# A change to a kernel

A Trainium2 kernel in Tile. Each change is traced through the code before it is run; then its result is given, and at the end why.

## The inputs

From the reference program:

~~~python
kernel_name = 'mk_seq_preln_d1_jaxref_r8_09df77'
_drawn_inputs = setup_inputs
def setup_inputs(seed: int=0):
    np.random.seed(seed)
    _w = jnp.asarray
    def _L0_attn_setup():
        import jax, jax.numpy as jnp
        import numpy as np
        HIDDEN = 512
        HEADS = 32
        D_K = HIDDEN // HEADS
        key = jax.random.key(seed)
        ks = jax.random.split(key, 5)
        scale = 1.0 / np.sqrt(HIDDEN)
        x = jax.random.normal(ks[0], (2, 256, HIDDEN), dtype=jnp.float32)
        w_q = jax.random.uniform(ks[1], (HIDDEN, HIDDEN), jnp.float32, -scale, scale)
        w_k = jax.random.uniform(ks[2], (HIDDEN, HIDDEN), jnp.float32, -scale, scale)
        w_v = jax.random.uniform(ks[3], (HIDDEN, HIDDEN), jnp.float32, -scale, scale)
        w_o = jax.random.uniform(ks[4], (HIDDEN, HIDDEN), jnp.float32, -scale, scale)
        return {'x': x, 'w_q': w_q, 'w_k': w_k, 'w_v': w_v, 'w_o': w_o}
    _L0_attn_in = _L0_attn_setup()
    def _L0_ffn_setup():
        import jax, jax.numpy as jnp
        import numpy as np
        import math
        SQRT7 = math.sqrt(7.0)
        EPS = 1e-05
        def int4_quant(x):
            beta = jnp.mean(jnp.abs(x), axis=-1, keepdims=True)
            x_q = jnp.clip(jnp.round(x * SQRT7 / (beta + EPS)), -8, 7)
            return x_q * (beta * SQRT7) / SQRT7
        def int8_quant(x):
            gamma = jnp.max(jnp.abs(x), axis=-1, keepdims=True)
            x_q = jnp.clip(jnp.round(x * 127.0 / (gamma + EPS)), -128, 127)
            return x_q * gamma / 127.0
        def bitlinear(x, w, scale):
            w_mean = jnp.mean(jnp.abs(w))
            w_q = jnp.clip(jnp.round(w / (w_mean + EPS)), -1.0, 1.0)
            w_eff = w_q * w_mean * scale
            return jnp.einsum('...i,oi->...o', x, w_eff)
        key = jax.random.key(seed)
        ks = jax.random.split(key, 4)
        H, I = (512, 1376)
        B, S = (2, 256)
        x = jax.random.normal(ks[0], (B, S, H), dtype=jnp.float32)
        w_gate = jax.random.uniform(ks[1], (I, H), jnp.float32, -1.0, 1.0) / np.sqrt(H)
        w_up = jax.random.uniform(ks[2], (I, H), jnp.float32, -1.0, 1.0) / np.sqrt(H)
        w_down = jax.random.uniform(ks[3], (H, I), jnp.float32, -1.0, 1.0) / np.sqrt(I)
        ones = jnp.ones((1,), jnp.float32)
        return {'x': x, 'w_gate': w_gate, 'w_up': w_up, 'w_down': w_down, 's_gate': ones, 's_up': ones, 's_down': ones}
    _L0_ffn_in = _L0_ffn_setup()
    _d = {'L0_attn_x': _L0_attn_in['x'], 'L0_attn_w_q': _L0_attn_in['w_q'], 'L0_attn_w_k': _L0_attn_in['w_k'], 'L0_attn_w_v': _L0_attn_in['w_v'], 'L0_attn_w_o': _L0_attn_in['w_o'], 'L0_ffn_w_gate': _L0_ffn_in['w_gate'], 'L0_ffn_w_up': _L0_ffn_in['w_up'], 'L0_ffn_w_down': _L0_ffn_in['w_down'], 'L0_ffn_s_gate': _L0_ffn_in['s_gate'], 'L0_ffn_s_up': _L0_ffn_in['s_up'], 'L0_ffn_s_down': _L0_ffn_in['s_down']}
    _x0 = _d['L0_attn_x']
    _d['L0_attn_x'] = jax.random.normal(jax.random.fold_in(jax.random.key(seed), 1), (2, 1024, 512), dtype=_x0.dtype)
    del _x0
    return _d
def setup_inputs(seed=0):
    import zlib
    import numpy as np
    out = dict(_drawn_inputs(seed))
    spreads = {}
    factors = {}
    for name, (base, spread) in spreads.items():
        noise = np.random.default_rng([zlib.crc32(name.encode()), seed]).standard_normal(out[name].shape)
        drawn = base * np.exp(spread * noise) if base else spread * noise
        out[name] = jnp.asarray(drawn.astype(out[name].dtype))
    for name, factor in factors.items():
        out[name] = (out[name] * factor).astype(out[name].dtype)
    return out
~~~

## The kernel

This version passes the check below. Parts that the changes do not touch are left out, as marked.

~~~python
import math
from collections import deque
from contextlib import ExitStack
import concourse.bass as bass
import concourse.tile as tile
from concourse import mybir
from concourse._compat import with_exitstack
from concourse.masks import make_identity
F32 = mybir.dt.float32
F32R = mybir.dt.float32r
BF16 = mybir.dt.bfloat16
FP8 = mybir.dt.float8e4
I32 = mybir.dt.int32
AF = mybir.ActivationFunctionType
ALU = mybir.AluOpType
AX = mybir.AxisListType
PSUM = bass.MemoryType.PSUM
DRAM = bass.MemoryType.DRAM
P = 128
SQRT7 = math.sqrt(7.0)
EPS = 1e-5
MAGIC = 1.5 * 2.0**23
RSQRT_SEED = 0x5F3759DF
SWAP16 = list(range(16, 32)) + list(range(16))
class Fillers:
    URGENT = 16
    WIDTH = {"proj": 4, "norm": 2, "ffn": 10, "back": 99}
    def __init__(self):
        self.now = self.slot = 0
        self.tasks = {kind: [] for kind in self.WIDTH}
        self.done = set()
        self.scores = 0
        self.held = []
        self.kind = "o"
    def add(self, name, gen, after=(), kind="proj", due=1e9):
        self.tasks[kind].append(
            {
                "name": name, "gen": gen, "after": set(after), "wake": 0, "take": False, "kind": "",
                "short": False, "due": due, "list": kind, "begun": False,
            }
        )
        self.tasks[kind].sort(key=lambda t: t["due"])
    def _bank(self):
        self.held = [x for x in self.held if x[1] is None or x[1] > self.now]
        kinds = [k for k, _ in self.held]
        if "o" not in kinds:
            return "o"
        return "s" if kinds.count("s") < self.scores else ""
    def _ready(self, task):
        if task["wake"] > self.now or not task["after"] <= self.done:
            return False
        return not task["take"] or self._bank()
    def _step(self, task):
        task["begun"] = True
        if task["take"]:
# ... lines 56 to 76 left out
    def _candidates(self):
        proj, norm, ffn = (self.tasks[k][: self.WIDTH[k]] for k in ("proj", "norm", "ffn"))
        urgent = [t for t in proj if t["due"] - self.slot < self.URGENT]
        return urgent + norm + ffn + proj[len(urgent) :]
    def urgent(self):
        return any(t["due"] - self.slot < self.URGENT for t in self.tasks["proj"])
    def left(self):
        return any(self.tasks.values())
    def _back(self):
        for task in list(self.tasks["back"]):
            if self._ready(task):
                self._step(task)
        for kind in ("proj", "norm"):
            for task in self.tasks[kind][: self.WIDTH[kind]]:
                if not task["begun"] and self._ready(task):
                    self._step(task)
    def run(self, budget, short=False):
        self._back()
        while budget > 0:
            task = next((t for t in self._candidates() if self._ready(t) and t["short"] >= short), None)
            if task is None:
                break
            budget -= self._step(task)
        self.now += 1
        return budget
    def turn(self):
        self._back()
        for task in self._candidates():
            while task in self.tasks[task["list"]] and self._ready(task):
                if self._step(task):
                    break
        self.now += 1
    def ensure(self, *names):
        start = self.now
        while not set(names) <= self.done:
            self.run(1e9)
            assert self.now - start < 400, names
@with_exitstack
# ... lines 115 to 129 left out
):
    nc = tc.nc
    ctx.enter_context(tc.manual_schedule())
    B, S, H = x.shape
    I = wgT.shape[1]
    NT = S // P
    KC = H // P
    NG = H // P
    QB = 512
    NQ = S // QB
    TQ = QB // P
    FC = (I + P - 1) // P
    SCALE = 0.25
    LEAD = 2
    const = ctx.enter_context(tc.tile_pool(name="const", bufs=1))
    sb = ctx.enter_context(tc.tile_pool(name="sb", bufs=1))
    sp = ctx.enter_context(tc.tile_pool(name="sp", bufs=3))
    dram = ctx.enter_context(tc.tile_pool(name="dram", bufs=1, space=DRAM))
    ps_s = ctx.enter_context(tc.tile_pool(name="ps_s", bufs=3, space=PSUM))
    ps_a = ctx.enter_context(tc.tile_pool(name="ps_a", bufs=1, space=PSUM))
    ps_o = ctx.enter_context(tc.tile_pool(name="ps_o", bufs=1, space=PSUM))
    fill = Fillers()
    eye = sb.tile([P, 512], F32, tag="tmp", name="eye", bufs=3)[:, :P]
    make_identity(nc, eye)
    identb = const.tile([P, P], BF16, name="identb")
    nc.vector.tensor_copy(identb, eye)
    identr = const.tile([P, P], F32R, name="identr")
    nc.vector.tensor_copy(identr, eye)
    ident = identr.bitcast(F32)
    onesr = const.tile([P, P], F32R, name="onesr")
# ... lines 160 to 162 left out
    lowrow = const.tile([P, 1], F32, name="lowrow")
# ... lines 164 to 166 left out
    second = const.tile([P, 1], I32, name="second")
# ... lines 168 to 170 left out
    negmagic = const.tile([P, 1], F32, name="negmagic")
    nc.vector.memset(negmagic, -MAGIC)
    mcols = [const.tile([P, TQ, P], F32R, name=f"mcols{k}") for k in range(2)]
    vst = [const.tile([P, 2, 4, 4, 32], F32, name=f"vst{k}") for k in range(1)]
# ... lines 175 to 180 left out
    wscale = [const.tile([P, 1], F32, name=f"wscale{m}") for m in range(3)]
    wg = const.tile([P, KC, I], FP8, name="wg")
    wu = const.tile([P, KC, I], FP8, name="wu")
    wd = const.tile([P, FC, H], FP8, name="wd")
    def wide(name):
        return sb.tile([P, 512], F32, tag="wide", name=name, bufs=2)
    def scores_psum(name):
        return ps_s.tile([P, 2, QB], F32, tag="s", name=name)
    def spare(name, dtype=F32, cols=512):
        if fill.kind == "s":
            return ps_s.tile([P, 2 * cols], dtype, tag="s", name=name)[:, :cols]
        return ps_o.tile([P, cols], dtype, tag="o", name=name)
    def inverse_root(dst, var, k, name):
        a = sp.tile([P, k], F32, tag="ra", name=f"ra_{name}")
        t = sp.tile([P, k], F32, tag="rt", name=f"rt_{name}")
        y = sp.tile([P, k], F32, tag="ry", name=f"ry_{name}")
        nc.vector.tensor_scalar(a, var, EPS, None, ALU.add)
        nc.vector.tensor_scalar(
            t.bitcast(I32), a.bitcast(I32), 1, None, ALU.logical_shift_right
        )
        nc.vector.tensor_scalar(
            y.bitcast(I32), t.bitcast(I32), -1, RSQRT_SEED, ALU.mult, ALU.add
        )
        for i in range(3):
            nc.vector.tensor_tensor(t, y, y, ALU.mult)
            nc.vector.scalar_tensor_tensor(t, t, -0.5, a, ALU.mult, ALU.mult)
            nc.vector.scalar_tensor_tensor(dst if i == 2 else y, t, 1.5, y, ALU.add, ALU.mult)
    xnT = {}
    def norm_inputs(b, half, fast, need=()):
        tiles = range(4 * half, 4 * half + 4)
        xs = {}
        for t in tiles:
            xs[t] = sb.tile([P, H], F32, tag="x", name=f"x_{b}_{t}", bufs=4)
            nc.sync.dma_start(xs[t], x[b, t * P : (t + 1) * P, :])
        yield ("gap", 4)
        mv = sp.tile([P, 4, 2], F32, tag="mv1", name=f"mv1_{b}_{half}")
        for i, t in enumerate(tiles):
            st = sp.tile([P, 6], F32, tag="bn", name=f"bn1_{b}_{t}")
# ... lines 219 to 221 left out
        r = sp.tile([P, 4], F32, tag="rstd1", name=f"rstd1_{b}_{half}")
# ... lines 223 to 225 left out
        xnT[b, half] = sb.tile([P, KC, QB], F32, tag=f"xnT{half}", name=f"xnT{b}_{half}")
# ... lines 227 to 241 left out
    qD = {
        (b, g, h): dram.tile([2, 8 * 32, QB], F32, name=f"qD_{b}_{g}_{h}")
# ... lines 244 to 247 left out
    kD = {(b, g): dram.tile([8 * 32, S], F32, name=f"kD_{b}_{g}") for b in range(B) for g in range(NG)}
    vD = {
        (b, g, s): dram.tile([P, NT, P], F32, name=f"vD_{b}_{g}_{s}")
# ... lines 251 to 254 left out
    wt = {}
    def done(names):
        while not set(names) <= fill.done:
            yield ("gap", 1)
    def proj_weights(ap, g, name):
        w = sb.tile([P, KC, P], F32, tag="w", name=name, bufs=4)
        nc.sync.dma_start(
            w, ap.rearrange("(c p) e -> p c e", p=P)[:, :, g * P : (g + 1) * P]
        )
        return w
    def project_qk(b, g, which, h, have):
# ... lines 266 to 275 left out
        ps = spare(f"ps{name}")
# ... lines 277 to 282 left out
        hi = sb.tile([P, QB], F32R, tag="hi", name=f"hi_{name}", bufs=2)
        lo = sb.tile([P, QB], F32R, tag="lo", name=f"lo_{name}", bufs=2)
        full = sb.tile([P, QB], F32, tag="full", name=f"full_{name}", bufs=1)
# ... lines 286 to 291 left out
        for l, part in enumerate((hi, lo)):
# ... lines 293 to 300 left out
    def doubled(w, s, name):
        d = sb.tile([P, 2, QB], F32, tag="e", name=name, bufs=4)[:, 0, :]
        d = d.rearrange("p (c r a d) -> p c r a d", c=KC, r=4, a=2)
        src = w.rearrange("p c (r s d) -> p c r s d", s=2, d=16)[:, :, :, s, :]
        for a in range(2):
            nc.gpsimd.tensor_copy(d[:, :, :, a, :], src)
        return d.rearrange("p c r a d -> p c (r a d)")
    def first_qk(n, which, h, w):
        b, hq, g, s = steps[n]
        name = f"{'qk'[which]}1_{n}_{h}"
        ps = spare(f"ps{name}")
# ... lines 312 to 315 left out
        if which == 0:
            qst[n] = [sb.tile([P, QB], F32R, tag="qst", name=f"qst_{n}_{l}", bufs=6) for l in range(2)]
# ... lines 318 to 320 left out
        if h == 0:
            kst[n] = sb.tile([P, S], F32R, tag="kst", name=f"kst_{n}", bufs=3)
        hi = sb.tile([P, QB], F32R, tag="hi", name=f"hi_{name}", bufs=2)
# ... lines 324 to 327 left out
    def step_k(n):
        b, _, g, s = steps[n]
        return kD[b, g].rearrange("(r s e) q -> s r e q", r=4, s=2)[s]
    def project_v(b, g, half, have):
        w = proj_weights(wvT, g, f"wv_{b}_{g}_{half}")
        yield ("gap", 4)
        yield from done(have)
        yield ("take",)
        ps = spare(f"psv_{b}_{g}_{half}")
# ... lines 337 to 358 left out
    steps = [
        (b, h, g, s) for b in range(B) for h in range(NQ) for g in range(NG) for s in range(2)
    ]
    kst, qst, vt = {}, {}, {}
    pm, mrow, probs = {}, {}, {}
    def load_k(n):
        kst[n] = sb.tile([P, S], F32R, tag="kst", name=f"kst_{n}", bufs=3)
        nc.sync.dma_start(kst[n].bitcast(F32), step_k(n))
    def load_q(n):
        b, h, g, s = steps[n]
        qst[n] = []
        for l in range(2):
            q = sb.tile([P, QB], F32R, tag="qst", name=f"qst_{n}_{l}", bufs=6)
            rows = qD[b, g, h][l].rearrange("(r s e) q -> s r e q", r=4, s=2)[s]
            nc.sync.dma_start(q.bitcast(F32), rows)
            qst[n].append(q)
    def load_v(n):
        b, h, g, s = steps[n]
        vt[n] = sb.tile([P, NT, 4, 32], F32, tag="v", name=f"v_{n}", bufs=2)
        nc.sync.dma_start(vt[n].rearrange("p t r e -> p (t r e)"), vD[b, g, s].rearrange("p t e -> p (t e)"))
    def max_tile(n, i, j):
        if i == 0 and n not in pm:
            pm[n] = sp.tile([P, TQ, 2, 4], F32, tag="pm", name=f"pm_{n}")
        return scores_psum(f"psm_{n}_{i}_{j}")
    def max_mm(n, i, j, ps, l):
        kh, t = divmod(i, TQ)
        for r in (2 * j, 2 * j + 1):
            rows = slice(32 * r, 32 * r + 32)
            nc.tensor.matmul(
                ps[:, r % 2, :],
                qst[n][l][rows, t * P : (t + 1) * P],
                kst[n][rows, kh * QB : (kh + 1) * QB],
                start=(l == 0),
                stop=(l == 1),
            )
    def max_reduce(n, i, j, ps):
        kh, t = divmod(i, TQ)
        nc.vector.tensor_reduce(pm[n][:, t, kh, 2 * j : 2 * j + 2], ps, AX.X, ALU.max, negate=True)
    def max_parts(n):
        m = sp.tile([P, TQ, 4], F32, tag="m", name=f"m_{n}")
        p = pm.pop(n)
        nc.vector.tensor_tensor(m, p[:, :, 0, :], p[:, :, 1, :], ALU.min)
        cols = mcols[n % 2].rearrange("p t (r c) -> p t r c", r=4)
        nc.vector.tensor_copy(cols[:, :, :, 0], m)
        nc.vector.tensor_tensor(cols[:, :, :, 1], m, cols[:, :, :, 0].bitcast(F32), ALU.subtract)
    def max_rows(n):
        ps = scores_psum(f"psn_{n}")[:, 0, :]
        for t in range(TQ):
            nc.tensor.matmul(
                ps[:, t * P : (t + 1) * P], mcols[n % 2][:, t, :], identr, start=True, stop=True
            )
        mrow[n] = sb.tile([P, QB], F32R, tag="mrow", name=f"mrow_{n}", bufs=2)
        nc.scalar.copy(mrow[n], ps)
    probs = {}
    def exp_mm(n, i, j, ps, l):
        for r in (2 * j, 2 * j + 1):
            rows = slice(32 * r, 32 * r + 32)
            if l < 2:
                left, right = kst[n][rows, i * P : (i + 1) * P], qst[n][l][rows, :]
            else:
                rows = slice(32 * r, 32 * r + 2)
                left, right = onesr[rows, :], mrow[n][rows, :]
            nc.tensor.matmul(ps[:, r % 2, :], left, right, start=(l == 0), stop=(l == 2))
    def exponentials(n, i, j, ps):
        e = sb.tile([P, 2, QB], F32, tag="e", name=f"e_{n}_{i}_{j}", bufs=4)
        nc.scalar.activation(e, ps, AF.Exp, scale=SCALE)
        probs.setdefault((n, i), {})[j] = e
    def scores(exps, maxs):
        es = [(*x, scores_psum(f"pse_{x[0]}_{x[1]}_{x[2]}")) for x in exps]
        ms = [(*x, max_tile(*x)) for x in maxs]
# ... lines 429 to 438 left out
    acc, po, OT = {}, {}, {}
    def weigh_values(n, i):
        if i == 0:
            acc[n] = ps_a.tile([P, QB], F32, tag="a", name=f"pso_{n}")
# ... lines 443 to 451 left out
        if i == NT - 1:
            po[n] = sb.tile([P, QB], F32, tag="po", name=f"po_{n}", bufs=3)
            nc.scalar.copy(po[n], acc[n])
    def normalise(n):
        b, h, g, _ = steps[n]
        p0, p1 = po.pop(n - 1), po.pop(n)
        dD = dram.tile([4, 2, QB], F32, name=f"dD_{n}")
        rD = dram.tile([4, 2, QB], F32, name=f"rD_{n}")
        yield ("gap", 3)
        for s, p in enumerate((p0, p1)):
            nc.sync.dma_start(dD[:, s, :], p[16 * (1 - s) :: 32, :])
        yield ("gap", 3)
        k = 8 * QB // P
        den = sp.tile([P, k], F32, tag="den", name=f"den_{n}", bufs=2)
        nc.sync.dma_start(den, bass.AP(dD.tensor, dD.offset, [[k, P], [1, k]]))
        yield ("gap", 4)
        nc.vector.copy_predicated(p0, second.to_broadcast([P, QB]), p1)
        nc.vector.reciprocal(den, den)
        yield ("gap", 2)
        nc.sync.dma_start(bass.AP(rD.tensor, rD.offset, [[k, P], [1, k]]), den)
        yield ("gap", 3)
        rden = sb.tile([P, QB], F32, tag="rden", name=f"rden_{n}", bufs=1)
        nc.sync.dma_start(
            rden, bass.AP(rD.tensor, rD.offset, [[QB, 8], [0, 16], [1, QB]])
        )
        yield ("gap", 4)
        OT[b, h, g] = sb.tile([P, QB], F32, tag="OT", name=f"OT_{b}_{h}_{g}", bufs=5)
        nc.gpsimd.tensor_tensor(OT[b, h, g], p0, rden, ALU.mult)
    def normalise_last(n):
        b, h, g, _ = steps[n]
        p0, p1 = po.pop(n - 1), po.pop(n)
        den = sb.tile([P, QB], F32, tag="rden", name=f"den_{n}", bufs=1)
        nc.scalar.copy(den, acc.pop(n))
        ot = sb.tile([P, QB], F32, tag="OT", name=f"OT_{b}_{h}_{g}", bufs=5)
        for i in range(TQ):
            cols = slice(i * P, (i + 1) * P)
            nc.vector.copy_predicated(den[:, cols], second.to_broadcast([P, P]), p0[:, cols])
            nc.vector.copy_predicated(p0[:, cols], second.to_broadcast([P, P]), p1[:, cols])
            nc.vector.stream_shuffle(den[:, cols], den[:, cols], SWAP16)
            nc.vector.reciprocal(den[:, cols], den[:, cols])
            nc.vector.tensor_tensor(ot[:, cols], p0[:, cols], den[:, cols], ALU.mult)
        OT[b, h, g] = ot
    wo = []
    def load_wo():
        for g in range(NG):
            t = const.tile([P, H], F32, name=f"wo{g}")
            nc.sync.dma_start(t, woT[g * P : (g + 1) * P, :])
            wo.append(t)
        yield ("gap", 1)
    mats = (
        [
            (ap, [(c, n, P, min(512, I - n)) for c in range(KC) for n in range(0, I, 512)])
            for ap in (wgT, wuT)
        ]
        + [(wdT, [(c, 0, min(P, I - c * P), H) for c in range(FC)])]
    )
    wsum, whalf = {}, {}
    def load_raw(m, i, name):
        ap, parts = mats[m]
        c, n, rows, cols = parts[i]
        t = sb.tile([P, 512], F32, tag="raw", name=f"{name}{m}_{c}_{n}", bufs=4)
        nc.gpsimd.dma_start(t[:rows, :cols], ap[c * P : c * P + rows, n : n + cols])
        return t
    def weight_sums():
        for m in range(3):
            wsum[m] = const.tile([P, 12], F32, name=f"wsum{m}")
            nc.gpsimd.memset(wsum[m], 0.0)
        todo = [(m, i) for m in range(3) for i in range(len(mats[m][1]))]
        raw = deque()
        for k in range(len(todo) + 3):
            if k < len(todo):
                raw.append(load_raw(*todo[k], "raw"))
            if k >= 3:
                m, i = todo[k - 3]
                c, n, rows, cols = mats[m][1][i]
                junk = sb.tile([P, 512], BF16, tag="junk", name=f"junk{m}_{i}", bufs=1)
# ... lines 528 to 534 left out
    def weight_means():
        tot = sp.tile([P, 3], F32, tag="wtot", name="wtot")
# ... lines 537 to 539 left out
        ps = spare("pswm")
        nc.tensor.matmul(ps[:, 0:3], ones, tot, start=True, stop=True)
        mean = sp.tile([P, 3], F32, tag="wmean", name="wmean")
# ... lines 543 to 547 left out
        h = const.tile([P, 3, 2], F32, name="whalf")
# ... lines 549 to 551 left out
    def weight_quant(m):
        h = whalf[0]
        parts = mats[m][1]
        raw = deque(load_raw(m, i, "raws") for i in range(2))
        yield ("gap", 2)
        for i, (c, n, rows, cols) in enumerate(parts):
# ... lines 558 to 560 left out
            low = sb.tile([P, 512], BF16, tag="low", name=f"low{m}_{i}", bufs=2)[:rows, :cols]
# ... lines 562 to 568 left out
    x2, stat = {}, {}
    def until(*what):
        while any(order >= 0 and f"{stage}_{order}" not in fill.done for stage, order in what):
            yield ("gap", 1)
    def output_proj(b, h, tiles):
        k = f"{b}_{h}_{tiles[0]}"
        w = len(tiles)
        xr = {}
        def residual(i):
            t = h * TQ + i
            xr[i] = wide(f"xr_{b}_{t}")
            nc.sync.dma_start(xr[i], x[b, t * P : (t + 1) * P, :])
        residual(tiles[0])
        mv = sp.tile([P, TQ, 2], F32, tag="mv2", name=f"mv2_{k}", bufs=3)[:, :w, :]
        for j, i in enumerate(tiles):
            if j + 1 < w:
                residual(tiles[j + 1])
            yield ("take",)
            ps = spare(f"psy_{b}_{h}_{i}")
            for g in range(NG):
                while (b, h, g) not in OT:
                    yield ("gap", 1)
                nc.tensor.matmul(
                    ps,
                    OT[b, h, g][:, i * P : (i + 1) * P],
                    wo[g],
                    start=(g == 0),
                    stop=(g == NG - 1),
                )
                if g < NG - 1:
                    yield ("pe", 860.0)
            yield from until(("ffn", (b * NQ + h) * TQ + i - 6))
            x2[b, h, i] = sb.tile([P, H], F32, tag="x2", name=f"x2_{b}_{h}_{i}", bufs=6)
            nc.vector.tensor_tensor(x2[b, h, i], ps, xr.pop(i), ALU.add)
            yield ("give",)
            yield ("pe", 860.0)
            st = sp.tile([P, 6], F32, tag="bn", name=f"bn2_{b}_{h}_{i}")
            nc.vector.bn_stats(st, x2[b, h, i])
            nc.vector.bn_aggr(mv[:, j, :], st)
        r, neg, dev, beta, a, c3, cg = (
            sp.tile([P, TQ], F32, tag=tag, name=f"{tag}_{k}", bufs=3)[:, :w]
            for tag in ("rstd2", "neg", "dev", "beta", "a4", "c3", "cg")
        )
        inverse_root(r, mv[:, :, 1], w, f"2_{k}")
        nc.vector.tensor_scalar(neg, mv[:, :, 0], -1.0, None, ALU.mult)
        yield ("gap", 1)
        for j, i in enumerate(tiles):
            junk = sb.tile([P, 512], BF16, tag="junk", name=f"junkx_{b}_{h}_{i}", bufs=1)
            nc.scalar.activation(
                junk, x2[b, h, i], AF.Abs, bias=neg[:, j : j + 1], accum_out=dev[:, j : j + 1]
            )
        yield ("gap", 1)
        nc.vector.scalar_tensor_tensor(beta, dev, 1.0 / H, r, ALU.mult, ALU.mult)
        nc.vector.tensor_scalar(a, beta, EPS, None, ALU.add)
        nc.vector.reciprocal(a, a)
        nc.vector.scalar_tensor_tensor(a, a, SQRT7, r, ALU.mult, ALU.mult)
        nc.vector.tensor_scalar(cg, beta, wscale[0], None, ALU.mult)
        nc.vector.tensor_tensor(cg, cg, cg, ALU.mult)
        nc.vector.scalar_tensor_tensor(c3, beta, wscale[1], cg, ALU.mult, ALU.mult)
        for j, i in enumerate(tiles):
            stat[b, h, i] = (mv[:, j, 0:1], a[:, j : j + 1], c3[:, j : j + 1])
    chunks = [(n, min(512, I - n)) for n in range(0, I, 512)]
    xqT, inter, iq = {}, {}, {}
    def ffn_input(b, h, i, last):
        k = f"{b}_{h}_{i}"
        order = (b * NQ + h) * TQ + i
        yield from until(("input", order - 1), ("product", order - 2))
        mean, a, _ = stat[b, h, i]
        xt = x2[b, h, i]
        xn = sb.tile([P, H], F32, tag="tmp", name=f"xn2_{k}", bufs=3)
# ... lines 639 to 644 left out
        xq = sb.tile([P, H], BF16, tag="xq", name=f"xq_{k}", bufs=1)
# ... lines 646 to 649 left out
        ps = spare(f"psxq_{k}", BF16, 1024)
        for c in range(KC):
            nc.tensor.transpose(ps[:, c * P : (c + 1) * P], xq[:, c * P : (c + 1) * P], identb)
        xqT[order] = sb.tile([P, KC, P], BF16, tag="xqT", name=f"xqT_{k}", bufs=2)
# ... lines 654 to 657 left out
    chunks = [(n, min(512, I - n)) for n in range(0, I, 512)]
    def ffn_product(b, h, i, last):
        k = f"{b}_{h}_{i}"
        order = (b * NQ + h) * TQ + i
        yield from until(("input", order), ("product", order - 1), ("quant", order - 2))
        xT = xqT.pop(order)
        inter[order] = sb.tile([P, I], F32, tag="inter", name=f"inter_{k}", bufs=2)
        g2 = {}
        def product(name, w, n, size):
            ps = spare(name)[:, :size]
            for c in range(KC):
                nc.tensor.matmul(
                    ps, xT[:, c, :], w[:, c, n : n + size], start=(c == 0), stop=(c == KC - 1)
                )
            return ps
        def gate(j):
            n, size = chunks[j]
            yield ("take",)
            ps = product(f"pg_{k}_{n}", wg, n, size)
            g2[j] = sb.tile([P, 512], F32, tag="g2", name=f"g2_{k}_{n}", bufs=2)[:, :size]
            nc.scalar.activation(g2[j], ps, AF.Relu)
            if last:
                nc.scalar.activation(g2[j], g2[j], AF.Square)
            else:
                nc.gpsimd.tensor_tensor(g2[j], g2[j], g2[j], ALU.mult)
            yield ("give",)
            yield ("pe", 900.0)
        def up(j):
            n, size = chunks[j]
            yield ("take",)
            ps = product(f"pu_{k}_{n}", wu, n, size)
            nc.vector.tensor_tensor(inter[order][:, n : n + size], ps, g2.pop(j), ALU.mult)
            yield ("give",)
            yield ("pe", 900.0)
        for f, j in ((gate, 0), (gate, 1), (up, 0), (gate, 2), (up, 1), (up, 2)):
            yield from f(j)
    def ffn_output(b, h, i, last):
        k = f"{b}_{h}_{i}"
        t = h * TQ + i
        order = (b * NQ + h) * TQ + i
        yield from until(("product", order))
        c3 = stat[b, h, i][2]
        v = inter.pop(order)
        gm, d, f, cd = (
            sp.tile([P, 1], F32, tag=s, name=f"{s}_{k}", bufs=4) for s in ("gm", "d8", "f8", "cd")
        )
        nc.vector.tensor_reduce(gm, v, AX.X, ALU.max, apply_absolute_value=True)
# ... lines 705 to 713 left out
        iq = sb.tile([P, I], BF16, tag="iq", name=f"iq_{k}", bufs=2)
        nc.scalar.activation(iq, v, AF.Identity, bias=negmagic)
# ... lines 716 to 718 left out
        iqT = sb.tile([P, FC, P], BF16, tag="iqT", name=f"iqT_{k}", bufs=1)
        for first, end in ((0, 8), (8, FC)):
# ... lines 721 to 736 left out
        yield ("gap", 1)
        yield ("take",)
        py = spare(f"py_{k}")
        for c in range(FC):
            rows = min(P, I - c * P)
            nc.tensor.matmul(
                py, iqT[:rows, c, :], wd[:rows, c, :], start=(c == 0), stop=(c == FC - 1)
            )
            if c in (3, 7):
                yield ("pe", 900.0)
        fill.done.add(f"down_{order}")
        y = sb.tile([P, H], F32, tag="tmp", name=f"y_{k}", bufs=3)
        nc.vector.scalar_tensor_tensor(y, py, cd, x2.pop((b, h, i)), ALU.mult, ALU.add)
        yield ("give",)
        yield ("pe", 700.0)
        yield ("gap", 2)
        nc.sync.dma_start(out[b, t * P : (t + 1) * P, :], y)
    def now(gen):
        for _ in gen:
            pass
    firsts = [norm_inputs(0, half, True) for half in range(2)]
    next(firsts[0])
    wk1 = proj_weights(wkT, 0, "wk1")
    wq1 = proj_weights(wqT, 0, "wq1")
    for k, ap in enumerate((s_gate, s_up, s_down)):
        t = const.tile([P, 1], F32, name=f"scale{k}")
        nc.sync.dma_start(t, ap.partition_broadcast(P))
        s_sb.append(t)
    early = [project_v(0, 0, half, ["ln_0_1"]) for half in range(2)]
    for gen in early:
        next(gen)
    next(firsts[1])
    w2 = {(s, k): doubled(w, s, f"w{'qk'[k]}2_{s}") for s in range(2) for k, w in ((1, wk1), (0, wq1))}
    for _ in range(5):
        next(firsts[0])
    fill.kind = "s"
    now(firsts[0])
    for _ in range(5):
# ... lines 775 to 777 left out
    fill.kind = "o"
    def first(n, *which):
        for k, h in which:
            yield ("take",)
            first_qk(n, k, h, w2[n, k])
            yield ("give",)
            yield ("pe", 3440.0)
    def keep_keys():
        yield ("gap", 2)
        for n in range(2):
            nc.sync.dma_start(step_k(n), kst[n].bitcast(F32))
    def due_k(n):
        return NT * n - 5
    def due_v(n):
        return NT * n + 8
# ... lines 793 to 799 left out
    for half in range(2):
# ... lines 801 to 803 left out
    for b in range(B):
# ... lines 805 to 814 left out
        for g in range(NG):
            n = first_step[b, 0, g]
            if b or g:
                fill.add(f"k_{b}_{g}_0", project_qk(b, g, 1, 0, have[:1]), due=due_k(n))
                fill.add(f"k_{b}_{g}_1", project_qk(b, g, 1, 1, have), [f"k_{b}_{g}_0"], due=due_k(n))
                fill.add(f"q_{b}_{g}_0", project_qk(b, g, 0, 0, have[:1]), due=due_k(n))
                for half in range(2):
                    fill.add(f"v_{b}_{g}_{half}", project_v(b, g, half, [have[half]]), due=due_v(n))
            fill.add(f"q_{b}_{g}_1", project_qk(b, g, 0, 1, have), due=due_k(first_step[b, 1, g]))
    LE = NT + LEAD
    NSTEP = len(steps)
    fill.add("sums", weight_sums(), ["first_1"], "back")
    fill.add("wo", load_wo(), ["sums"], "back")
    fill.add("means", weight_means(), ["sums"], "back")
    for m in range(3):
        fill.add(f"quant{m}", weight_quant(m), [f"quant{m - 1}"] if m else ["means"], "back")
    ffns = deque()
    for b in range(B):
        for h in range(NQ):
            last = b == B - 1 and h == NQ - 1
            ready = [f"norm_{b}_{h}_{g}" for g in range(NG - last)] + ["wo"]
            for tiles in ((0, 1), (2, 3)) if b == B - 1 else (tuple(range(TQ)),):
                name = f"out_{b}_{h}_{tiles[0]}"
                ffns.append((name, output_proj(b, h, tiles), ready, 0))
                for i in tiles:
                    order = (b * NQ + h) * TQ + i
                    quants = [f"quant{m}" for m in range(3)]
                    for stage, gen in (("input", ffn_input), ("product", ffn_product), ("ffn", ffn_output)):
                        after = [name] if stage == "input" else quants
                        due = 3 * order + {"input": 5, "product": 3, "ffn": 1}[stage]
                        ffns.append((f"{stage}_{order}", gen(b, h, i, last), after, due))
    def feed():
        while ffns and set(ffns[0][2]) <= fill.done | {ffns[0][2][0]}:
            name, gen, after, due = ffns.popleft()
            fill.add(name, gen, after, "ffn", due)
    SHARE, MORE = 1300.0, 1800.0
    left = 0.0
    for T in range(LE + NT * NSTEP + 1):
        fill.slot = T
        ne, ie = divmod(T - LE, NT)
        nm, im = divmod(T, NT)
        nw, iw = divmod(T - LE - 1, NT)
        fill.scores = int(T < LE - 1 or T >= NT * NSTEP)
# ... lines 858 to 863 left out
        if (T - 8) % NT == 0 and 0 <= (T - 8) // NT < NSTEP:
# ... lines 865 to 867 left out
            load_v(n)
        if T in (TQ, NT):
            fill.ensure(f"first_{T // NT}")
        if im == 0 and 0 < nm <= NSTEP:
            max_parts(nm - 1)
        exps = [(ne, ie, j) for j in range(2)] if 0 <= ne < NSTEP else []
        maxs = [(nm, im, j) for j in (1, 0)] if nm < NSTEP else []
        mixed = bool(exps and maxs)
        if mixed:
            scores(exps[:1], maxs[:1])
        elif exps:
            scores(exps, [])
        if 0 <= nw < NSTEP:
            weigh_values(nw, iw)
            if iw == NT - 1 and nw % 2 and nw < NSTEP - 1:
                b, h, g, _ = steps[nw]
                fill.add(f"norm_{b}_{h}_{g}", normalise(nw), (), "back")
        feed()
        fill.run(100.0, short=True)
        if mixed:
            scores(exps[1:], maxs[1:])
        elif maxs:
            scores([], maxs)
        if im == 1 and 0 < nm <= NSTEP:
            max_rows(nm - 1)
        share = MORE if fill.urgent() else SHARE
        left = fill.run(min(share + left, share))
    fill.scores = 3
    normalise_last(NSTEP - 1)
    while ffns or fill.left():
        feed()
        fill.turn()
def kernel(
    L0_attn_x,
    L0_attn_w_q,
    L0_attn_w_k,
    L0_attn_w_v,
    L0_attn_w_o,
    L0_ffn_w_gate,
    L0_ffn_w_up,
    L0_ffn_w_down,
    L0_ffn_s_gate,
    L0_ffn_s_up,
    L0_ffn_s_down,
):
    import numpy as np
    import concourse.bacc as bacc
    from concourse.bass_utils import run_bass_kernel_spmd
    given = {
        "x": L0_attn_x,
        "wqT": np.asarray(L0_attn_w_q).T,
        "wkT": np.asarray(L0_attn_w_k).T,
        "wvT": np.asarray(L0_attn_w_v).T,
        "woT": np.asarray(L0_attn_w_o).T,
        "wgT": np.asarray(L0_ffn_w_gate).T,
        "wuT": np.asarray(L0_ffn_w_up).T,
        "wdT": np.asarray(L0_ffn_w_down).T,
        "s_gate": L0_ffn_s_gate,
        "s_up": L0_ffn_s_up,
        "s_down": L0_ffn_s_down,
    }
    nc = bacc.Bacc("TRN2", target_bir_lowering=False, num_devices=1)
    arrays, args = {}, []
    for name, a in given.items():
        a = np.ascontiguousarray(a)
        arrays[f"in_{name}"] = a
        args.append(
            nc.dram_tensor(f"in_{name}", a.shape, mybir.dt.from_np(a.dtype), kind="ExternalInput").ap()
        )
    shape = arrays["in_x"].shape
    args.append(nc.dram_tensor("out", shape, F32, kind="ExternalOutput").ap())
    with tile.TileContext(nc) as tc:
        kernel_body(tc, *args)
    r = run_bass_kernel_spmd(nc, [arrays], core_ids=[0])
    return r.results[0]["out"]
~~~

## The check

Each version is built for the chip and then run in the instruction-level simulator with its race detector on. The run must end, and the outputs must be finite and agree with the reference within bounds. A version can fail by a data race, a semaphore race, a deadlock, NaN or inf, wrong values, a read of memory that it has not written, or a refusal by the build. The simulator fills memory that was never written with NaN and refuses most reads of bytes that still belong to an earlier tile. Tile gives a tile its slot at its first write; tiles of one tag take their slots in the order in which the code first writes them, while other ready work may be reordered; a deadlock over slots is found when the kernel is built. The race detector takes semaphore waits and drains, with what follows from them, as order. Queue order serves between TensorE's matmuls and transposes, except in the row-tile case below; on another engine it does not order a compute instruction's write after an earlier compute instruction's read, whatever the distance. It also counts as data races, when nothing orders them, two engines on one PSUM bank and 32-partition quadrant, reads included; two matmuls from different row tiles of one tiling mode into one bank and quadrant; and two Pool instructions in which different Q7 cores both read or both write the same 16 partitions, the cores being counted from each operand's start partition. A wait on an engine's compute instruction covers its earlier compute instructions. Most reads of SBUF or PSUM bytes last written under another tensor's name are refused, padding included.

## Change 1, to the kernel above

~~~diff
--- before.py
+++ after.py
@@ -111,6 +111,53 @@
         while not set(names) <= self.done:
             self.run(1e9)
             assert self.now - start < 400, names
+class Line:
+    AHEAD = 0.4
+    LAG = {"PE": 0.3, "ACT": 0.15, "DVE": 0.1, "POOL": 0.15}
+    def __init__(self, banks):
+        self.banks = banks
+        self.open = [0.0] * len(banks)
+        self.engine = dict.fromkeys(self.LAG, 0.0)
+        self.events = {}
+        self.tasks = []
+    def add(self, gen, order):
+        self.tasks.append({"gen": gen, "order": order, "ready": 0.0, "want": next(gen), "bank": None})
+    def _start(self, task):
+        engine, _, what = task["want"]
+        after = what.get("after", ())
+        if not all(e in self.events for e in after):
+            return None
+        start = max([task["ready"], self.engine[engine]] + [self.events[e] for e in after])
+        if what.get("bank"):
+            start = max(start, min(self.open))
+        return start
+    def run(self):
+        while self.tasks:
+            found = None
+            for task in self.tasks:
+                start = self._start(task)
+                if start is None:
+                    continue
+                key = start + self.AHEAD * task["order"]
+                if found is None or key < found[0]:
+                    found = (key, start, task)
+            _, start, task = found
+            engine, us, what = task["want"]
+            if what.get("bank"):
+                k = self.open.index(min(self.open))
+                self.open[k] = 1e9
+                task["bank"] = k
+            self.bank = self.banks[task["bank"]] if task["bank"] is not None else None
+            self.engine[engine] = start + us
+            task["ready"] = start + us + self.LAG[engine]
+            if what.get("done"):
+                self.events[what["done"]] = task["ready"]
+            if what.get("free"):
+                self.open[task["bank"]] = task["ready"]
+            try:
+                task["want"] = next(task["gen"])
+            except StopIteration:
+                self.tasks.remove(task)
 @with_exitstack
 def kernel_body(
     ctx: ExitStack,
@@ -477,20 +524,29 @@
         yield ("gap", 4)
         OT[b, h, g] = sb.tile([P, QB], F32, tag="OT", name=f"OT_{b}_{h}_{g}", bufs=5)
         nc.gpsimd.tensor_tensor(OT[b, h, g], p0, rden, ALU.mult)
-    def normalise_last(n):
-        b, h, g, _ = steps[n]
-        p0, p1 = po.pop(n - 1), po.pop(n)
-        den = sb.tile([P, QB], F32, tag="rden", name=f"den_{n}", bufs=1)
-        nc.scalar.copy(den, acc.pop(n))
-        ot = sb.tile([P, QB], F32, tag="OT", name=f"OT_{b}_{h}_{g}", bufs=5)
-        for i in range(TQ):
-            cols = slice(i * P, (i + 1) * P)
-            nc.vector.copy_predicated(den[:, cols], second.to_broadcast([P, P]), p0[:, cols])
-            nc.vector.copy_predicated(p0[:, cols], second.to_broadcast([P, P]), p1[:, cols])
-            nc.vector.stream_shuffle(den[:, cols], den[:, cols], SWAP16)
-            nc.vector.reciprocal(den[:, cols], den[:, cols])
-            nc.vector.tensor_tensor(ot[:, cols], p0[:, cols], den[:, cols], ALU.mult)
-        OT[b, h, g] = ot
+    tokens = {}
+    def divide(ps, s, tiles):
+        ps = ps.rearrange("p (t r e) -> p t r e", r=4, e=32)
+        n = ps.shape[1]
+        r = sp.tile([P, TQ, 4, 1], F32, tag="den", name=f"rtok_{s}_{tiles.start}", bufs=2)[:, :n]
+        nc.vector.reciprocal(r, ps[:, :, :, 16 * (1 - s) : 16 * (1 - s) + 1])
+        nc.vector.tensor_tensor(
+            tokens[0].rearrange("p t (r e) -> p t r e", r=4)[:, tiles, :, 16 * s : 16 * s + 16],
+            ps[:, :, :, 16 * s : 16 * s + 16],
+            r.to_broadcast([P, n, 4, 16]),
+            ALU.mult,
+        )
+    def first_tokens(n):
+        tokens[0] = sb.tile([P, TQ, P], F32, tag="full", name="tokens", bufs=1)
+        p = po.pop(n)
+        yield ("gap", 2)
+        yield ("take",)
+        ps = spare(f"pst_{n}")
+        for t in range(TQ):
+            nc.tensor.transpose(ps[:, t * P : (t + 1) * P], p[:, t * P : (t + 1) * P], ident)
+        divide(ps, 0, slice(0, TQ))
+        yield ("give",)
+        yield ("pe", 900.0)
     wo = []
     def load_wo():
         for g in range(NG):
@@ -751,6 +807,208 @@
         yield ("pe", 700.0)
         yield ("gap", 2)
         nc.sync.dma_start(out[b, t * P : (t + 1) * P, :], y)
+    def partial_output(b, h):
+        xr = {}
+        def residual(i):
+            t = h * TQ + i
+            xr[i] = wide(f"xr_{b}_{t}")
+            nc.sync.dma_start(xr[i], x[b, t * P : (t + 1) * P, :])
+        residual(0)
+        for i in range(TQ):
+            if i + 1 < TQ:
+                residual(i + 1)
+            yield ("take",)
+            ps = spare(f"psy_{b}_{h}_{i}")
+            for g in range(NG - 1):
+                nc.tensor.matmul(
+                    ps, OT[b, h, g][:, i * P : (i + 1) * P], wo[g], start=(g == 0), stop=(g == NG - 2)
+                )
+                if g < NG - 2:
+                    yield ("pe", 860.0)
+            yield from until(("ffn", (b * NQ + h) * TQ + i - 6))
+            x2[b, h, i] = sb.tile([P, H], F32, tag="x2", name=f"x2_{b}_{h}_{i}", bufs=6)
+            nc.vector.tensor_tensor(x2[b, h, i], ps, xr.pop(i), ALU.add)
+            yield ("give",)
+            yield ("pe", 860.0)
+    def the_end(n):
+        b, h, g, _ = steps[n]
+        banks = [ps_s.tile([P, 2, 512], F32, tag="s", name=f"end_{k}")[:, j, :] for k in range(3) for j in range(2)]
+        banks.append(ps_o.tile([P, 512], F32, tag="o", name="end_o"))
+        banks.append(ps_a.tile([P, 512], F32, tag="a", name="end_a"))
+        line = Line(banks)
+        p1 = po.pop(n)
+        ot = sb.tile([P, QB], F32, tag="OT", name=f"OT_{b}_{h}_{g}", bufs=5)
+        stats = sp.tile([P, TQ, 2], F32, tag="mv2", name="mv2_end", bufs=3)
+        names = ("rstd2", "neg", "dev", "beta", "a4", "c3", "cg")
+        r, neg, dev, beta, a, c3, cg = (
+            sp.tile([P, TQ], F32, tag=tag, name=f"{tag}_end", bufs=3) for tag in names
+        )
+        def values(k):
+            tiles = slice(2 * k, 2 * k + 2)
+            cols = [slice(t * P, (t + 1) * P) for t in (2 * k, 2 * k + 1)]
+            yield "PE", 0.6, {"bank": True}
+            ps = line.bank[:, : 2 * P]
+            for j in range(2):
+                nc.tensor.transpose(ps[:, j * P : (j + 1) * P], p1[:, cols[j]], ident)
+            yield "DVE", 0.6, {"free": True}
+            divide(ps, 1, tiles)
+            yield "PE", 0.6, {"bank": True}
+            ps = line.bank[:, : 2 * P]
+            for j in range(2):
+                nc.tensor.transpose(ps[:, j * P : (j + 1) * P], tokens[0][:, 2 * k + j, :], ident)
+            yield "ACT", 0.4, {"free": True, "done": f"ot{k}"}
+            nc.scalar.copy(ot[:, 2 * k * P : 2 * (k + 1) * P], ps)
+        def output(i):
+            yield "PE", 1.8, {"bank": True, "after": (f"ot{i // 2}",)}
+            ps = line.bank
+            xt = x2[b, h, i]
+            nc.tensor.matmul(ps, ident, xt, start=True, stop=False)
+            nc.tensor.matmul(ps, ot[:, i * P : (i + 1) * P], wo[g], start=False, stop=True)
+            yield "ACT", 0.6, {}
+            nc.scalar.copy(xt, ps)
+            yield "DVE", 0.9, {"free": True, "done": f"moments{i}"}
+            st = sp.tile([P, 6], F32, tag="bn", name=f"bn2_end_{i}")
+            nc.vector.bn_stats(st, ps)
+            nc.vector.bn_aggr(stats[:, i, :], st)
+        def scales(k):
+            c = slice(2 * k, 2 * k + 2)
+            yield "DVE", 0.2, {"after": tuple(f"moments{i}" for i in (2 * k, 2 * k + 1)), "done": f"neg{k}"}
+            nc.vector.tensor_scalar(neg[:, c], stats[:, c, 0], -1.0, None, ALU.mult)
+            yield "DVE", 2.5, {"done": f"rstd{k}"}
+            inverse_root(r[:, c], stats[:, c, 1], 2, f"2_end_{k}")
+            yield "DVE", 1.3, {"after": (f"dev{2 * k}", f"dev{2 * k + 1}"), "done": f"scale{k}"}
+            nc.vector.scalar_tensor_tensor(beta[:, c], dev[:, c], 1.0 / H, r[:, c], ALU.mult, ALU.mult)
+            nc.vector.tensor_scalar(a[:, c], beta[:, c], EPS, None, ALU.add)
+            nc.vector.tensor_scalar(cg[:, c], beta[:, c], wscale[0], None, ALU.mult)
+            nc.vector.reciprocal(a[:, c], a[:, c])
+            nc.vector.tensor_tensor(cg[:, c], cg[:, c], cg[:, c], ALU.mult)
+            nc.vector.scalar_tensor_tensor(a[:, c], a[:, c], SQRT7, r[:, c], ALU.mult, ALU.mult)
+            nc.vector.scalar_tensor_tensor(c3[:, c], beta[:, c], wscale[1], cg[:, c], ALU.mult, ALU.mult)
+        def deviation(i):
+            yield "ACT", 0.9, {"after": (f"neg{i // 2}",), "done": f"dev{i}"}
+            junk = sb.tile([P, 512], BF16, tag="junk", name=f"junkx_end_{i}", bufs=1)
+            nc.scalar.activation(
+                junk, x2[b, h, i], AF.Abs, bias=neg[:, i : i + 1], accum_out=dev[:, i : i + 1]
+            )
+        xT, g2, v = {}, {}, {}
+        def inputs(i):
+            mean, scale = stats[:, i, 0:1], a[:, i : i + 1]
+            first = i == 0
+            yield ("DVE", 0.5, {"after": ("scale0",)}) if first else ("POOL", 1.1, {"after": (f"scale{i // 2}",)})
+            xn = sb.tile([P, H], F32, tag="tmp", name=f"xn2_end_{i}", bufs=3)
+            (nc.vector if first else nc.gpsimd).tensor_scalar(xn, x2[b, h, i], mean, scale, ALU.subtract, ALU.mult)
+            yield "DVE", 0.8, {}
+            nc.vector.tensor_scalar(xn, xn, -8.0, 7.0, ALU.max, ALU.min)
+            xq = sb.tile([P, H], BF16, tag="xq", name=f"xq_end_{i}", bufs=1)
+            nc.vector.tensor_scalar(xq, xn, MAGIC, -MAGIC, ALU.add, ALU.add)
+            yield "PE", 0.35, {"bank": True}
+            ps = line.bank.bitcast(BF16)
+            for c in range(KC):
+                nc.tensor.transpose(ps[:, c * P : (c + 1) * P], xq[:, c * P : (c + 1) * P], identb)
+            yield "ACT", 0.5, {"free": True, "done": f"x{i}"}
+            xT[i] = sb.tile([P, KC, P], BF16, tag="xqT", name=f"xqT_end_{i}", bufs=2)
+            nc.scalar.copy(xT[i].rearrange("p c t -> p (c t)"), ps[:, : KC * P])
+            v[i] = sb.tile([P, I], F32, tag="inter", name=f"inter_end_{i}", bufs=2)
+        def product(w, i, n, size):
+            ps = line.bank[:, :size]
+            for c in range(KC):
+                nc.tensor.matmul(
+                    ps, xT[i][:, c, :], w[:, c, n : n + size], start=(c == 0), stop=(c == KC - 1)
+                )
+            return ps
+        def gate(i, j):
+            n, size = chunks[j]
+            yield "PE", 0.0021 * size, {"bank": True, "after": (f"x{i}",)}
+            ps = product(wg, i, n, size)
+            yield "ACT", 0.6, {"free": True}
+            t = sb.tile([P, 2, QB], F32, tag="e", name=f"g2_end_{i}_{j}", bufs=4)[:, 0, :size]
+            nc.scalar.activation(t, ps, AF.Relu)
+            yield "ACT", 0.6, {"done": f"g{i}_{j}"}
+            nc.scalar.activation(t, t, AF.Square)
+            g2[i, j] = t
+        def up(i, j):
+            n, size = chunks[j]
+            behind = (f"q{i - 2}",) if i > 1 else ()
+            yield "PE", 0.0021 * size, {"bank": True, "after": (f"x{i}",)}
+            ps = product(wu, i, n, size)
+            yield "DVE", 0.7, {"free": True, "after": (f"g{i}_{j}",) + behind, "done": f"p{i}_{j}"}
+            nc.vector.tensor_tensor(v[i][:, n : n + size], ps, g2.pop((i, j)), ALU.mult)
+        halves = ((0, 8), (8, FC))
+        iq, iqT = {}, {}
+        def scale_out(i):
+            gm, d, f, cd = (
+                sp.tile([P, 1], F32, tag=t, name=f"{t}_end_{i}", bufs=4) for t in ("gm", "d8", "f8", "cd")
+            )
+            cc = c3[:, i : i + 1]
+            yield "DVE", 1.6, {"after": tuple(f"p{i}_{j}" for j in range(len(chunks)))}
+            nc.vector.tensor_reduce(gm, v[i], AX.X, ALU.max, apply_absolute_value=True)
+            yield "DVE", 0.8, {}
+            nc.vector.tensor_scalar(gm, gm, cc, None, ALU.mult)
+            nc.vector.tensor_scalar(d, gm, EPS, None, ALU.add)
+            nc.vector.tensor_scalar(cd, gm, 1.0 / 127.0, wscale[2], ALU.mult, ALU.mult)
+            nc.vector.reciprocal(d, d)
+            nc.vector.tensor_scalar(f, d, 127.0, cc, ALU.mult, ALU.mult)
+            scale[i] = cd
+            iq[i] = sb.tile([P, I], BF16, tag="iq", name=f"iq_end_{i}", bufs=2)
+            for k, (first, end) in enumerate(halves):
+                cols = slice(first * P, min(end * P, I))
+                yield "DVE", (0.75, 0.3)[k], {"done": f"v{i}_{k}"}
+                nc.vector.tensor_scalar(v[i][:, cols], v[i][:, cols], f, MAGIC, ALU.mult, ALU.add)
+        scale = {}
+        def down_part(i, k):
+            first, end = halves[k]
+            cols = slice(first * P, min(end * P, I))
+            yield "ACT", (1.1, 0.45)[k], {"after": (f"v{i}_{k}",), **({"done": f"q{i}"} if k else {})}
+            nc.scalar.activation(iq[i][:, cols], v[i][:, cols], AF.Identity, bias=negmagic)
+            yield "PE", (0.6, 0.3)[k], {"bank": True}
+            ps = line.bank.bitcast(BF16)
+            for c in range(first, end):
+                rows = min(P, I - c * P)
+                nc.tensor.transpose(
+                    ps[:rows, (c - first) * P : (c - first + 1) * P], iq[i][:, c * P : c * P + rows], identb
+                )
+            yield "ACT", (1.0, 0.6)[k], {"free": True, "done": f"t{i}_{k}"}
+            if k == 0:
+                iqT[i] = sb.tile([P, S], F32, tag="kst", name=f"iqT_end_{i}", bufs=3)[:, : FC * P // 2].bitcast(BF16)
+            full = min(end, I // P)
+            nc.scalar.copy(iqT[i][:, first * P : full * P], ps[:, : (full - first) * P])
+            if full < end:
+                rows = I - full * P
+                nc.scalar.copy(
+                    iqT[i][:rows, full * P : end * P], ps[:rows, (full - first) * P : (end - first) * P]
+                )
+        def down(i):
+            t = h * TQ + i
+            yield "PE", 1.9, {"bank": True, "after": (f"t{i}_0",)}
+            ps = line.bank
+            def part(first, end):
+                for c in range(first, end):
+                    rows = min(P, I - c * P)
+                    nc.tensor.matmul(
+                        ps, iqT[i][:rows, c * P : (c + 1) * P], wd[:rows, c, :], start=(c == 0), stop=(c == FC - 1)
+                    )
+            part(*halves[0])
+            yield "PE", 0.7, {"after": (f"t{i}_1",)}
+            part(*halves[1])
+            yield "DVE", 0.75, {"free": True}
+            y = sb.tile([P, H], F32, tag="wide", name=f"y_end_{i}", bufs=2)
+            nc.vector.scalar_tensor_tensor(y, ps, scale[i], x2.pop((b, h, i)), ALU.mult, ALU.add)
+            nc.sync.dma_start(out[b, t * P : (t + 1) * P, :], y)
+        for k in range(2):
+            line.add(values(k), 2 * k)
+            line.add(scales(k), 2 * k)
+        for i in range(TQ):
+            line.add(output(i), 2 * (i // 2))
+            line.add(deviation(i), 2 * (i // 2))
+            line.add(inputs(i), i)
+            for j in range(len(chunks)):
+                line.add(gate(i, j), i)
+                line.add(up(i, j), i)
+            line.add(scale_out(i), i)
+            for k in range(2):
+                line.add(down_part(i, k), i)
+            line.add(down(i), i)
+        line.run()
     def now(gen):
         for _ in gen:
             pass
@@ -833,6 +1091,9 @@
         for h in range(NQ):
             last = b == B - 1 and h == NQ - 1
             ready = [f"norm_{b}_{h}_{g}" for g in range(NG - last)] + ["wo"]
+            if last:
+                ffns.append((f"part_{b}_{h}", partial_output(b, h), ready, 100))
+                continue
             for tiles in ((0, 1), (2, 3)) if b == B - 1 else (tuple(range(TQ)),):
                 name = f"out_{b}_{h}_{tiles[0]}"
                 ffns.append((name, output_proj(b, h, tiles), ready, 0))
@@ -882,6 +1143,8 @@
             if iw == NT - 1 and nw % 2 and nw < NSTEP - 1:
                 b, h, g, _ = steps[nw]
                 fill.add(f"norm_{b}_{h}_{g}", normalise(nw), (), "back")
+            if iw == NT - 1 and nw == NSTEP - 2:
+                fill.add("tokens", first_tokens(nw), (), "ffn", 0)
         feed()
         fill.run(100.0, short=True)
         if mixed:
@@ -892,11 +1155,10 @@
             max_rows(nm - 1)
         share = MORE if fill.urgent() else SHARE
         left = fill.run(min(share + left, share))
-    fill.scores = 3
-    normalise_last(NSTEP - 1)
     while ffns or fill.left():
         feed()
         fill.turn()
+    the_end(NSTEP - 1)
 def kernel(
     L0_attn_x,
     L0_attn_w_q,
~~~

### Trace

1. Hunks in order.
- Class `Line`: a Python list scheduler that picks emission order and hands out PSUM banks. It issues no instructions.
- `normalise_last` is replaced by `divide` and `first_tokens`: tags "den" (bufs=2) and "full" (bufs=1), one `spare` bank, fp32 transposes.
- `partial_output`: tags "wide" and "x2" (bufs=6), `spare` banks, g = 0..2 only.
- `the_end`: a list of PSUM tiles from `ps_s`, `ps_o`, `ps_a`; SBUF tags OT, mv2, the statistics tags, junk, tmp, xq, xqT, inter, e, iq, kst, wide; FFN for the last four token tiles.
- `ffns`: for the last (b, h), one "part" task instead of outputs and FFN stages.
- Main loop: "tokens" task at nw = NSTEP-2; `fill.scores = 3` and `normalise_last` go, `the_end(NSTEP - 1)` comes last.

2. Layout in `divide`. `normalise` takes denominators from rows `16 * (1 - s) :: 32` and picks the second 16 rows of each 32 from p1. After the transpose those rows are columns: `ps[:, :, :, 16 * (1 - s) : 16 * (1 - s) + 1]` is the denominator and `16 * s : 16 * s + 16` the values. For s=0 that is column 16 and columns 0..15; for s=1, column 0 and columns 16..31. The two calls together fill all 32 columns of each head group in `tokens`. Each DVE instruction has at most one PSUM tensor input. The layout is right.

3. Is `po` available? S=1024 gives NT=8, NQ=2, and NSTEP=2*2*4*2=32. `first_tokens` pops po[30] after `weigh_values(30, 7)` has made it. The last T is LE+256=266, so nw=31, iw=7 makes po[31], which `the_end` pops. Every row of `acc` is copied by `nc.scalar.copy(po[n], acc[n])`. Closed by that line, as far as `weigh_values` is printed.

4. Can `partial_output` hang while it holds a bank in `until(("ffn", order - 6))`? Its readiness needs norm_1_1_2, added at T = 10+1+8*29+7 = 250, with about 19 turns of gaps, so it starts near T=269, past the last loop turn. By then `fill.scores` has stayed 1 (T >= 256), so `_bank` can still give "s" when "o" is held, and ffn_6..ffn_9 can proceed. Its order-6 wait matches the six x2 slots. "wide" has two slots and residual(i+1) follows the consumption of residual(i-1). The loss of `fill.scores = 3` costs banks only. `_step` is partly left out; the printed lines show no hang.

5. The PSUM list in `the_end`:
`banks = [ps_s.tile([P, 2, 512], F32, tag="s", name=f"end_{k}")[:, j, :] for k in range(3) for j in range(2)]`.
The intent reads as three two-bank tiles, each cut in two. By hand: k=0,j=0 calls `ps_s.tile`; k=0,j=1 calls it again; and so on. The call is inside both loops, so it runs 3*2 = 6 times. That makes six tiles of tag "s", each 2*512*4 = 4096 bytes (two banks), of which each list entry uses one half. The name repeats in pairs, but no printed line makes `tile()` look up an earlier tile by name; it allocates one.

6. How many slots has tag "s"? `ps_s = ... tile_pool(name="ps_s", bufs=3, space=PSUM)`: three slots, six banks. With `ps_o` and `ps_a` of one bank each, all eight banks are taken, so six two-bank tiles cannot be live together. Is one released before the fourth is first written? A slot comes at first write and is released only after all accessors of its tile.

7. Bank picks in `Line.run`: `k = self.open.index(min(self.open))`, with `open` all 0.0 at first.
- values(0), PE, start 0: bank 0, open[0]=1e9.
- values(1), PE, key 0.6+0.8=1.4, beats values(0)'s second PE step at 1.6: bank 1.
- values(0) second transpose, start 1.6: bank 2; bank 0 was reopened at 1.6, but 0.0 entries remain.
- values(1) second transpose, start about 2.2: bank 3, the fourth "s" tile.
- output(0), output(1), output(2), output(3): banks 4, 5, 6, 7.
So the fourth tile is first written by the fourth PE group.

8. Are the first three tiles finished then? After banks 0..7 have each served once, `min(self.open)` gives the earliest freed. inputs(0)'s transposes at about 14.5 find open[0]=1.6 the least, so they write bank 0; inputs(1) takes the next, and gates and ups go on with the list through four token tiles. Tile 0 therefore has accessors emitted after the first write to tile 3, and likewise tiles 1 and 2.

9. Follow the wait. PE's transposes into tile 3 need a slot; its holders are tiles 0, 1 and 2. Tile 0's release depends on inputs(0)'s transposes, written later in PE's order under `tc.manual_schedule()`. Those need xq of tile 0, which needs scale0, moments0/1, output(0)/(1) and thus ot0. output(0) itself writes bank 4, the fifth "s" tile, which wants another slot. So tile 3 waits for instructions that are behind tiles 3 and 4: a cycle. Even with PE free to reorder, output(0) and output(1) need slots for tiles 4 and 5, and the release of any of 0..2 stands behind their results. The cycle closes regardless of timing.

10. xqT (2 slots): by the `Line` times, gate and up of tile 0 are all emitted by about 21, tile 1's by about 28, and inputs(2) starts near 30, after scale1. "inter": `behind = (f"q{i - 2}",)` holds up(2) and up(3). "e" (4 slots): at most three gates stand ahead of their ups. iqT: 11*128/2 = 704 of 1024 fp32 columns, and the last chunk uses 96 rows in writer and reader alike. The part-0 copy precedes part 1 by list order on ties, so `iqT[i]` exists.

11. PSUM rules in the new matmuls: output(i) has `start=True` on the identity matmul, then accumulates; down(i) sets start only at c=0. Eight bf16 transposes take 8*128*2 = 2048 bytes, one bank. The ACT copy and DVE `bn_stats` of one bank are two engines on one bank; Tile serialises them within a tensor. The Trainium skill's PSUM page allows a synchronised read and says a transpose writes its input dtype; these hold.

12. Weighing: the arithmetic and events of the tail hold, but six live two-bank tiles share three slots, with later uses of the first three behind the first writes of the others. This does not hang on schedule luck and would be met while the kernel is built. The forecast is a deadlock over the slots of tag "s". The remaining chance of a pass is that a repeated name yields the same tile, which no printed line supports.

Verdict before the run: it deadlocks (chance of passing: 8 in 100).

### Result

The version deadlocked.

~~~text
DeadlockException: Deadlock detected!
Tile end_1_12817 (needed by I-12860, InstMatmult from kernel.py::858) is waiting for a slot of tag 's' of pool 'ps_s' (bufs=3); all of that tag's slots are held by end_0_12814, end_0_12815, end_1_12816.
If the tiles on a line above must be live at the same time, raise bufs= for their tag or give some of them another tag.
  line 1201, in kernel: with tile.TileContext(nc) as tc:
~~~

## Trying a fix

Steps 5 to 9 found this fault. The waiting tile end_1_12817 is list entry 3; holders end_0_12814, end_0_12815 and end_1_12816 are entries 0 to 2, filling bufs=3 of tag 's'. The repair must make each two-bank tile once and slice it twice.

~~~diff
--- before.py
+++ after.py
@@ -833,5 +833,6 @@
     def the_end(n):
         b, h, g, _ = steps[n]
-        banks = [ps_s.tile([P, 2, 512], F32, tag="s", name=f"end_{k}")[:, j, :] for k in range(3) for j in range(2)]
+        pairs = [ps_s.tile([P, 2, 512], F32, tag="s", name=f"end_{k}") for k in range(3)]
+        banks = [pair[:, j, :] for pair in pairs for j in range(2)]
         banks.append(ps_o.tile([P, 512], F32, tag="o", name="end_o"))
         banks.append(ps_a.tile([P, 512], F32, tag="a", name="end_a"))
~~~

Three tiles now fit the three slots of tag 's', and six halves plus the two single banks are the eight entries that Line expects, so its order of emission is unchanged. Two halves share a tensor, but each fills its own 2 KiB bank. The deadlock may have hidden a slot cycle in an SBUF tag such as "e" or "inter", or a wrong value in the tail; steps 2, 10 and 11 make either unlikely. Chance of passing: 85 in 100.

The patched version passed the check.

The run bears out the cause and shows that the SBUF tags and values the forecast feared pass the check; the patched version was not run on a chip. The patch cures the fault for the check: three tiles are made, and their six halves still serve as separate entries of `banks`. It gives up no part of the change.

## Why change 1 failed

The rule is that tiles of one tag share its `bufs` slots, and a slot returns only after all accessors of its tile. It comes from Tile's semantics; a repeated name does not join two calls.

Before the change, the end of the kernel took its banks through `spare`, a fresh tile for each use, so a slot came back after that short use. A list of banks kept for the whole tail has no such protection.

On a chip. The build stops while the instructions are being ordered, so no program exists and nothing reaches a chip.

The trace in hindsight. Steps 5 to 9 decided it, and they hold. The run of change 1 confirms step 5's reading that a repeated name gives a new tile. The bank picks of step 7 recount correctly from the times in `Line`.

Steps 10 and 11 were open while the build stopped first; the patched version passed with those slot orders and matmuls unchanged. Steps 3 and 4 rest partly on the left-out lines of `weigh_values` and `_step`, and the pass agrees with their conclusions. Step 4's figure of T=269 is wrong, though. The main loop calls `fill.run` twice for each T, and each call adds one to `now`. If `_step` counts a gap in units of `now`, as the printed test on `wake` suggests, 19 turns of gaps take about ten values of T, so norm_1_1_2 can end near T=260, inside the loop. The step's conclusion stands, because `fill.scores` is 1 from T=256 on.

To carry over. When a loop or a list comprehension calls a pool's `tile()` and keeps a slice of each result, count the calls, not the distinct names, against the tag's `bufs`, and check whether early tiles are used again after later ones are first written.
